# A change to a kernel

A Trainium2 kernel in Tile for eight cores. Each change is traced through the code before it is run; then its result is given, and at the end why.

## The inputs

From the reference program:

~~~python
kernel_name = 'mk_adj_resnorm_d1_adj_r2_5202cc'
~~~

The reference program's inputs, by name, type and shape, before any split over the cores:

~~~text
x: bfloat16 [128, 128, 384]
adj: bfloat16 [128, 128, 128]
L0_gnn_wq: bfloat16 [384, 384]
L0_gnn_bq: bfloat16 [384]
L0_gnn_wk: bfloat16 [384, 384]
L0_gnn_bk: bfloat16 [384]
L0_gnn_wv: bfloat16 [384, 384]
L0_gnn_bv: bfloat16 [384]
L0_gnn_wo: bfloat16 [384, 384]
L0_gnn_bo: bfloat16 [384]
L0_gnn_w1: bfloat16 [384, 1536]
L0_gnn_b1: bfloat16 [1536]
L0_gnn_w2: bfloat16 [1536, 384]
L0_gnn_b2: bfloat16 [384]
L0_gnn_alpha1: bfloat16 [384]
L0_gnn_gamma1: bfloat16 [384]
L0_gnn_alpha2: bfloat16 [384]
L0_gnn_gamma2: bfloat16 [384]
~~~

## The kernel

This version passes the check below.

~~~python
from concourse import bass, mybir
from concourse.libnrt import (
    PhysicalAddress,
    get_dma_mask_from_physical,
    logical_to_physical_core_id,
)
from concourse.masks import make_identity
BF = mybir.dt.bfloat16
F32 = mybir.dt.float32
ACTF = mybir.ActivationFunctionType
ALU = mybir.AluOpType
AX = mybir.AxisListType
ENG = mybir.EngineType
NB = 16
G = 4
NG = NB // G
NL = 2
D = 384
H = 8
DH = 48
FF = 1536
KT = 3
FT = 12
SCALE = DH**-0.5
ROOT_D = D**0.5
def input_shard_spec():
    return {}
def _phys(logical, node):
    return logical_to_physical_core_id(logical, node, trn_type="TRN2")
def kernel(tc, ins, outs):
    nc = tc.nc
    V, S, P, T = nc.vector, nc.scalar, nc.gpsimd, nc.tensor
    out = outs[0]
    w = {k[7:]: v for k, v in ins.items() if k.startswith("L0_gnn_")}
    x_in, adj_in = ins["x"], ins["adj"]
    import contextlib
    with contextlib.ExitStack() as es:
        cst = es.enter_context(tc.sbuf_pool(name="cst", bufs=1))
        big = es.enter_context(tc.sbuf_pool(name="big", bufs=2))
        wk2 = es.enter_context(tc.sbuf_pool(name="wk2", bufs=2))
        sm = es.enter_context(tc.sbuf_pool(name="sm", bufs=8))
        ps = es.enter_context(tc.psum_pool(name="ps", bufs=8))
        def bank(name="bank"):
            return ps.tile([128, 512], F32, name=name, tag="bank")
        def half(tile):
            return tile[:].bitcast(BF)
        rx = cst.tile([128, 7, NL, D], BF, name="rx")
        dpool = es.enter_context(tc.tile_pool(name="dpool", bufs=1, space=bass.MemoryType.DRAM))
        rxd = dpool.tile([7, NB - NL, 128, D], BF, name="rxd")
        res = cst.tile([128, NB, D], BF, name="res")
        x_all = cst.tile([128, NB, D], BF, name="x_all")
        adj_all = cst.tile([128, NB, 128], BF, name="adj_all")
        ident = cst.tile([128, 128], BF, name="ident")
        pid = nc.sync.partition_id()
        def load_x(lo, hi):
            nc.sync.dma_start(out=x_all[:, lo:hi, :],
                              in_=x_in[bass.ds(pid * NB + lo, hi - lo)].rearrange("b p d -> p b d"))
        def load_adj(lo, hi):
            nc.sync.dma_start(out=adj_all[:, lo:hi, :],
                              in_=adj_in[bass.ds(pid * NB + lo, hi - lo)].rearrange("b p d -> p b d"))
        def wload(name, kt, n, eng):
            t = cst.tile([128, kt, n], BF, name=name + "_sb")
            eng.dma_start(out=t[:], in_=w[name].rearrange("(k p) n -> p k n", p=128))
            return t
        vec = cst.tile([28, 128], BF, name="vec")
        V.memset(vec[:], 0.0)
        V.memset(vec[0:1, :].rearrange("o (g c) -> o g c", c=32)[:, :, :16], 1.0)
        warm = cst.tile([128, 512], BF, name="warm")
        V.memset(warm[:], 0.0)
        wqd = wload("wq", KT, D, nc.scalar)
        for i, nme in enumerate(("bq", "bk")):
            lo = 22 + 3 * i
            nc.scalar.dma_start(out=vec[lo : lo + 2, :].rearrange("t (g c) -> t g c", c=32),
                                in_=w[nme].rearrange("(t g e) -> t g e", t=2, e=DH)[:, :, :32])
            nc.scalar.dma_start(out=vec[lo + 2 : lo + 3, :].rearrange("o (g j c) -> o g j c", j=2, c=16),
                                in_=w[nme].rearrange("(o j g e) -> o g j e", o=1, j=2, e=DH)[:, :, :, 32:])
        make_identity(nc, ident[:])
        load_x(0, 2)
        load_x(2, 4)
        wkd = wload("wk", KT, D, nc.sync)
        load_adj(0, 4)
        wv = wload("wv", KT, D, nc.sync)
        nc.sync.dma_start(out=vec[19:22, :], in_=w["bv"].rearrange("(t c) -> t c", c=128))
        wo = wload("wo", KT, D, nc.sync)
        def bcast(name):
            t = cst.tile([128, D], BF, name=name + "_b")
            nc.sync.dma_start(out=t[:], in_=w[name][:].partition_broadcast(128))
            return t
        bo_b = bcast("bo")
        load_x(4, 8)
        load_adj(4, 8)
        nc.sync.dma_start(out=vec[13:16, :], in_=w["alpha1"].rearrange("(t c) -> t c", c=128))
        nc.sync.dma_start(out=vec[16:19, :], in_=w["gamma1"].rearrange("(t c) -> t c", c=128))
        nc.sync.dma_start(out=vec[1:13, :], in_=w["b1"].rearrange("(t c) -> t c", c=128))
        al1_b = bcast("alpha1")
        ga1_b = bcast("gamma1")
        b2_b = bcast("b2")
        w1 = wload("w1", KT, FF, nc.sync)
        load_x(8, 12)
        load_adj(8, 12)
        w2 = wload("w2", FT, D, nc.sync)
        al2_b = bcast("alpha2")
        ga2_b = bcast("gamma2")
        load_x(12, 16)
        load_adj(12, 16)
        mhalf = cst.tile([128, 1], F32, name="mhalf")
        V.memset(mhalf[:], -0.5)
        tick = cst.tile([128, 1], F32, name="tick")
        S.activation(tick[:], mhalf[:], ACTF.Exp)
        wps = bank()
        for _ in range(9):
            T.matmul(wps[:], warm[:, :128], warm[:], start=True, stop=True)
        wqp = cst.tile([128, KT, 3, 128], BF, name="wqp")
        wkp = cst.tile([128, KT, 3, 128], BF, name="wkp")
        def permute(wp, wd):
            src = wd[:].rearrange("p k (h e) -> p k h e", e=DH)
            V.tensor_copy(wp[:, :, 0:2, :].rearrange("p k t (g c) -> p k (t g) c", c=32), src[:, :, :, :32])
            dst = wp[:, :, 2, :].rearrange("p k (g j c) -> p k g j c", j=2, c=16)
            for j in range(2):
                V.tensor_copy(dst[:, :, :, j, :], src[:, :, 4 * j : 4 * j + 4, 32:])
        vtb = cst.tile([128, 28], BF, name="vtb")
        vt = cst.tile([128, 28], F32, name="vt")
        modd = cst.tile([128, 1], F32, name="modd")
        bqs = cst.tile([128, 3], F32, name="bqs")
        def consts_qk():
            tp = bank()
            T.transpose(half(tp)[:, :28], vec[:], ident[:28, :28])
            V.tensor_copy(vt[:, 22:28], half(tp)[:, 22:28])
            V.tensor_copy(vt[:, 0:1], half(tp)[:, 0:1])
            V.tensor_scalar(out=bqs[:], in0=vt[:, 22:25], scalar1=SCALE, scalar2=None, op0=ALU.mult)
            V.tensor_scalar(out=modd[:], in0=vt[:, 0:1], scalar1=-1.0, scalar2=1.0, op0=ALU.mult, op1=ALU.add)
        bo_c = cst.tile([128, D], F32, name="bo_c")
        b1c = cst.tile([128, FT], F32, name="b1c")
        gb_b = cst.tile([128, D], BF, name="gb_b")
        al2_f = cst.tile([128, D], F32, name="al2_f")
        def consts_late():
            tp = bank()
            T.transpose(half(tp)[:, :28], vec[:], ident[:28, :28])
            V.tensor_copy(vtb[:, 19:22], half(tp)[:, 19:22])
            p = bank()
            for k in range(KT):
                T.matmul(p[:, :D], vtb[:, 19 + k : 20 + k].to_broadcast([128, 128]), wo[:, k, :],
                         start=k == 0, stop=k == KT - 1)
            V.tensor_add(bo_c[:], p[:, :D], bo_b[:])
        def consts_ffn():
            tp = bank()
            T.transpose(half(tp)[:, :28], vec[:], ident[:28, :28])
            V.tensor_copy(vtb[:, 1:19], half(tp)[:, 1:19])
            V.tensor_copy(vt[:, 1:19], half(tp)[:, 1:19])
            p2 = bank()
            for f in range(FT):
                for k in range(KT):
                    T.matmul(p2[:, f : f + 1], w1[:, k, f * 128 : (f + 1) * 128], vtb[:, 16 + k : 17 + k],
                             start=k == 0, stop=k == KT - 1)
            V.tensor_add(b1c[:], vt[:, 1:13], p2[:, :FT])
            for k in range(KT):
                V.tensor_scalar(out=w1[:, k, :], in0=w1[:, k, :], scalar1=vt[:, 13 + k : 14 + k], scalar2=None,
                                op0=ALU.mult)
            V.tensor_scalar(out=al2_f[:], in0=al2_b[:], scalar1=ROOT_D, scalar2=None, op0=ALU.mult)
        def inv_root(dst, src, eps):
            P.tensor_scalar(out=dst[:], in0=src, scalar1=eps, scalar2=None, op0=ALU.add)
            P.tensor_tensor(out=dst[:], in0=dst[:], in1=mhalf[:], op=ALU.pow)
        st = {}
        rl_all = cst.tile([128, NB, H], F32, name="rl_all")
        et_all = cst.tile([128, NB, 128], BF, name="et_all")
        vs = []
        for i in range(8):
            v = cst.tile([128, H, DH + 1], BF, name=f"v{i}")
            P.memset(v[:, :, DH : DH + 1], 1.0)
            vs.append(v)
        def stage_ax(g, k):
            d = st.setdefault(g, {})
            if k == 0:
                d["xT"] = big.tile([128, KT, 512], BF, name="xT")
                d["qT"] = big.tile([128, 3, 512], BF, name="qT")
                d["kT"] = big.tile([128, 4, 512], BF, name="kT")
                d["x1T"] = big.tile([128, KT, 512], BF, name="x1T")
            tp = bank("ax")
            for b in range(G):
                T.transpose(half(tp)[:, b * 128 : (b + 1) * 128], x_all[:, g * G + b, k * 128 : (k + 1) * 128],
                            ident[:])
            V.tensor_copy(d["xT"][:, k, :], half(tp)[:, :512])
        def stage_aj(g):
            tp = bank("aj")
            for b in range(G):
                T.transpose(half(tp)[:, b * 128 : (b + 1) * 128], adj_all[:, g * G + b, :], ident[:])
            S.activation(et_all[:, g * G : (g + 1) * G, :].rearrange("p b k -> p (b k)"), half(tp)[:, :512], ACTF.Exp)
        def stage_aq(g, t):
            d = st[g]
            p = bank("aq")
            for k in range(KT):
                T.matmul(p[:], wqp[:, k, t, :], d["xT"][:, k, :], start=k == 0, stop=k == KT - 1)
            S.activation(d["qT"][:, t, :], p[:], ACTF.Identity, bias=bqs[:, t : t + 1], scale=SCALE)
        def stage_ak(g, t):
            d = st[g]
            p = bank("ak")
            for k in range(KT):
                T.matmul(p[:], wkp[:, k, t, :], d["xT"][:, k, :], start=k == 0, stop=k == KT - 1)
            bias = vt[:, 25 + t : 26 + t]
            if t < 2:
                V.tensor_scalar(out=d["kT"][:, t, :], in0=p[:], scalar1=bias, scalar2=None, op0=ALU.add)
            else:
                V.tensor_scalar(out=d["kT"][:, 2, :], in0=p[:], scalar1=bias, scalar2=vt[:, 0:1], op0=ALU.add,
                                op1=ALU.mult)
                V.tensor_scalar(out=d["kT"][:, 3, :], in0=p[:], scalar1=bias, scalar2=modd[:], op0=ALU.add,
                                op1=ALU.mult)
        def stage_av(g, b):
            p = bank("av")
            for k in range(KT):
                T.matmul(p[:, :D], st[g]["xT"][:, k, b * 128 : (b + 1) * 128], wv[:, k, :], start=k == 0,
                         stop=k == KT - 1)
            S.activation(vs[(g * G + b) % 8][:, :, :DH], p[:, :D].rearrange("p (h c) -> p h c", c=DH), ACTF.Copy)
        bt = {}
        def stage_b1(i0):
            d = st[i0 // G]
            sp = [bank("b1") for _ in range(4)]
            for b in range(2):
                cs = slice((i0 + b) % G * 128, ((i0 + b) % G + 1) * 128)
                for j in range(2):
                    for g in range(4):
                        r = slice(32 * g, 32 * g + 32)
                        o = sp[g][:, (b * 2 + j) * 128 : (b * 2 + j + 1) * 128]
                        T.matmul(o, d["kT"][r, j, cs], d["qT"][r, j, cs], start=True, stop=False,
                                 tile_position=(32 * g, 0))
                    for g in range(4):
                        r = slice(32 * g, 32 * g + 32)
                        o = sp[g][:, (b * 2 + j) * 128 : (b * 2 + j + 1) * 128]
                        T.matmul(o, d["kT"][r, 2 + j, cs], d["qT"][r, 2, cs], start=False, stop=True,
                                 tile_position=(32 * g, 0))
            pe = wk2.tile([128, 4, 2, 2, 128], BF, name="pe")
            for g in range(4):
                S.activation(pe[:, g].rearrange("p b j q -> p (b j q)"), sp[g][:], ACTF.Exp)
            for b in range(2):
                pr = wk2.tile([128, 4, 2, 128], BF, name="pr", bufs=4)
                bt[i0 + b] = {"pr": pr}
                V.tensor_tensor(out=pr[:], in0=pe[:, :, b],
                                in1=et_all[:, i0 + b, :].unsqueeze(1).unsqueeze(1).to_broadcast([128, 4, 2, 128]),
                                op=ALU.mult)
        def stage_b2a(i):
            e = bt[i]
            e["xb"] = xb = wk2.tile([128, D], F32, name="xb", bufs=4)
            P.tensor_tensor(out=xb[:], in0=x_all[:, i, :], in1=bo_c[:], op=ALU.add)
            cx = bank("b2a")
            v = vs[i % 8]
            for h in range(H):
                T.matmul(cx[:, h * 49 : (h + 1) * 49], e["pr"][:, h % 4, h // 4, :], v[:, h, :],
                         start=True, stop=True)
            c3 = cx[:, : H * 49].rearrange("p (h c) -> p h c", c=49)
            rl = rl_all[:, i, :]
            V.reciprocal(rl, c3[:, :, DH])
            e["cxn"] = cxn = wk2.tile([128, H, DH], BF, name="cxn")
            V.tensor_tensor(out=cxn[:], in0=c3[:, :, :DH], in1=rl.unsqueeze(2).to_broadcast([128, H, DH]), op=ALU.mult)
        def stage_b2b(i):
            e = bt[i]
            ct = bank("b2b")
            cf = e["cxn"][:].rearrange("p h c -> p (h c)")
            for k in range(KT):
                T.transpose(half(ct)[:, k * 128 : (k + 1) * 128], cf[:, k * 128 : (k + 1) * 128], ident[:])
            e["cT"] = cT = wk2.tile([128, D], BF, name="cT")
            V.tensor_copy(cT[:], half(ct)[:, :D])
        def stage_b3(i):
            e = bt[i]
            ao = bank("b3")
            for k in range(KT):
                T.matmul(ao[:, :D], e["cT"][:, k * 128 : (k + 1) * 128], wo[:, k, :], start=k == 0, stop=k == KT - 1)
            r = wk2.tile([128, D], F32, name="r")
            V.tensor_tensor(out=r[:], in0=ao[:, :D], in1=e["xb"][:], op=ALU.add)
            sq = wk2.tile([128, D], BF, name="sq")
            ss = sm.tile([128, 1], F32, name="ss")
            S.activation(sq[:], r[:], ACTF.Square, accum_out=ss[:])
            rs = sm.tile([128, 1], F32, name="rs")
            inv_root(rs, ss[:], 1e-6 * D)
            e["rn"] = rn = wk2.tile([128, D], BF, name="rn")
            P.tensor_scalar(out=rn[:], in0=r[:], scalar1=rs[:], scalar2=ROOT_D, op0=ALU.mult, op1=ALU.mult)
        def stage_b4(i):
            e, d = bt.pop(i), st[i // G]
            cs = slice(i % G * 128, (i % G + 1) * 128)
            rt = bank("b4")
            for k in range(KT):
                T.transpose(half(rt)[:, k * 128 : (k + 1) * 128], e["rn"][:, k * 128 : (k + 1) * 128], ident[:])
            V.tensor_copy(d["x1T"][:, :, cs], half(rt)[:, :D].rearrange("p (k q) -> p k q", k=KT))
            rr = wk2.tile([128, D], BF, name="rr", bufs=14)
            d["rr", i] = rr
            P.tensor_tensor(out=rr[:], in0=e["rn"][:], in1=al1_b[:], op=ALU.mult)
            P.tensor_tensor(out=rr[:], in0=rr[:], in1=gb_b[:], op=ALU.add)
        def stage_c(g, f):
            d = st[g]
            if f == 0:
                d["hT"] = big.tile([128, FT, 512], BF, name="hT")
            p = bank("cc")
            for k in range(KT):
                T.matmul(p[:], w1[:, k, f * 128 : (f + 1) * 128], d["x1T"][:, k, :], start=k == 0, stop=k == KT - 1)
            S.activation(d["hT"][:, f, :], p[:], ACTF.Silu, bias=b1c[:, f : f + 1])
        def stage_d(i):
            d = st[i // G]
            cs = slice(i % G * 128, (i % G + 1) * 128)
            y = bank("dd")
            for f in range(FT):
                T.matmul(y[:, :D], d["hT"][:, f, cs], w2[:, f, :], start=f == 0, stop=f == FT - 1)
            xg = wk2.tile([128, D], BF, name="xg")
            V.tensor_tensor(out=xg[:], in0=x_all[:, i, :], in1=ga2_b[:], op=ALU.add)
            s = wk2.tile([128, D], F32, name="s")
            V.tensor_tensor(out=s[:], in0=y[:, :D], in1=d["rr", i][:], op=ALU.add)
            sq = wk2.tile([128, D], BF, name="sq")
            ss = sm.tile([128, 1], F32, name="ss")
            S.activation(sq[:], s[:], ACTF.Square, accum_out=ss[:])
            rs = sm.tile([128, 1], F32, name="rs")
            inv_root(rs, ss[:], 1e-6 * D)
            z = wk2.tile([128, D], BF, name="z")
            V.scalar_tensor_tensor(out=z[:], in0=s[:], scalar=rs[:], in1=al2_f[:], op0=ALU.mult, op1=ALU.mult)
            u = wk2.tile([128, D], BF, name="u")
            V.tensor_tensor(out=u[:], in0=z[:], in1=xg[:], op=ALU.add)
            bs = sm.tile([128, 6], F32, name="bs")
            V.bn_stats(out=bs[:], in_=u[:])
            mv = sm.tile([128, 2], F32, name="mv")
            V.bn_aggr(out=mv[:], in_=bs[:])
            rs3 = sm.tile([128, 1], F32, name="rs3")
            inv_root(rs3, mv[:, 1:2], 1e-5)
            V.tensor_scalar(out=res[:, i, :], in0=u[:], scalar1=mv[:, 0:1], scalar2=rs3[:], op0=ALU.subtract,
                            op1=ALU.mult)
        chunks = [(0, 4), (4, 8), (8, 12), (12, 14), (14, 16)]
        def landing(r, lo, hi):
            if lo >= NB - NL:
                return rx[:, r, lo - NB + NL : hi - NB + NL, :]
            return rxd[r, lo:hi].rearrange("b p d -> p b d")
        def landed(lo, hi):
            return rx[:, :, lo - NB + NL : hi - NB + NL, :] if lo >= NB - NL else rxd[:, lo:hi]
        def send(cc, c):
            lo, hi = chunks[c]
            for arm in tc.SwitchCoreId([ENG.Pool], n=256):
                rank, node = arm.logical % 8, arm.node_id_4
                base = arm.logical - rank
                if rank:
                    dst = _phys(base, node)
                    pa = PhysicalAddress.from_phys(dst, node_id=node)
                    cc.remote_dma(landing(rank - 1, lo, hi), res[:, lo:hi, :], remote_sem=cc.sems[c], pid=pa.pnc,
                                  routing_id=pa.rid, dma_engine_mask=get_dma_mask_from_physical(int(arm) % 128, dst))
                else:
                    n = sum(bin(get_dma_mask_from_physical(_phys(base + r, node), int(arm) % 128)).count("1")
                            for r in range(1, 8))
                    cc.wait_entry_barrier(synchronizes=[])
                    cc.wait_inc(cc.sems[c], n, acquire=[landed(lo, hi)])
        def store(c):
            lo, hi = chunks[c]
            for arm in tc.SwitchCoreId([ENG.SP], n=256):
                if arm.logical % 8 == 0:
                    nc.sync.dma_start(out=out[lo:hi].rearrange("b p d -> p b d"), in_=res[:, lo:hi, :])
                    for r in range(1, 8):
                        nc.sync.dma_start(out=out[r * NB + lo : r * NB + hi].rearrange("b p d -> p b d"),
                                          in_=landing(r - 1, lo, hi))
        with tc.collective(replica_groups=[list(range(8))], shared_outs=[rx[:], rxd[:]], sems=len(chunks)) as cc:
            send_after = {hi - 1: c for c, (lo, hi) in enumerate(chunks)}
            def dd(i):
                if 0 <= i < NB:
                    stage_d(i)
                    if i in send_after:
                        send(cc, send_after[i])
            with contextlib.nullcontext():
                for k in range(KT):
                    stage_ax(0, k)
                permute(wqp, wqd)
                consts_qk()
                permute(wkp, wkd)
                for t in range(3):
                    stage_aq(0, t)
                    stage_ak(0, t)
                stage_aj(0)
                for b in range(G):
                    stage_av(0, b)
                fa = {"x": stage_ax, "j": stage_aj, "k": stage_ak, "q": stage_aq, "v": stage_av}
                slot_a = {2: [("k", 0)], 4: [("q", 0)], 5: [("k", 1)], 7: [("q", 1)], 8: [("k", 2)], 10: [("q", 2)]}
                for g in range(NG + 2):
                    def next_a(*units):
                        if g + 1 < NG:
                            for u in units:
                                fa[u[0]](g + 1, *u[1:])
                    next_a(("j",))
                    if g < NG:
                        stage_b1(g * G)
                    next_a(("x", 0), ("x", 1), ("x", 2))
                    if g < NG:
                        stage_b1(g * G + 2)
                    next_a(("v", 0), ("v", 1), ("v", 2), ("v", 3))
                    if g == 0:
                        consts_late()
                    if g == 1:
                        consts_ffn()
                    for s in range(FT):
                        if g == 0 and s == 3:
                            V.tensor_add(gb_b[:], ga1_b[:], b2_b[:])
                        if 0 <= g - 1 < NG:
                            stage_c(g - 1, s)
                        if s % 3 == 0:
                            dd((g - 2) * G + s // 3)
                        if g < NG:
                            for n in range(G):
                                i, o = g * G + n, s - 2 * n
                                if o == 0:
                                    stage_b2a(i)
                                if o == 1:
                                    stage_b2b(i)
                                if o == 2:
                                    stage_b3(i)
                                if o == 4:
                                    stage_b4(i)
                        next_a(*slot_a.get(s, []))
            for c in range(len(chunks)):
                store(c)
~~~

## The check

Each version is built for the chip and then run in the instruction-level simulator with its race detector on. The run must end, and the outputs must be finite and agree with the reference within bounds. A version can fail by a data race, a semaphore race, a deadlock, NaN or inf, wrong values, a read of memory that it has not written, or a refusal by the build. The simulator fills memory that was never written with NaN and refuses most reads of bytes that still belong to an earlier tile. Tile gives a tile its slot at its first write; tiles of one tag take their slots in the order in which the code first writes them, while other ready work may be reordered; a deadlock over slots is found when the kernel is built.

## Change 1, to the kernel above

~~~diff
--- before.py
+++ after.py
@@ -62,17 +62,19 @@
             t = cst.tile([128, kt, n], BF, name=name + "_sb")
             eng.dma_start(out=t[:], in_=w[name].rearrange("(k p) n -> p k n", p=128))
             return t
-        vec = cst.tile([28, 128], BF, name="vec")
-        V.memset(vec[:], 0.0)
-        V.memset(vec[0:1, :].rearrange("o (g c) -> o g c", c=32)[:, :, :16], 1.0)
+        vq = cst.tile([7, 128], BF, name="vq")
+        vo = cst.tile([3, 128], BF, name="vo")
+        vf = cst.tile([18, 128], BF, name="vf")
+        V.memset(vq[0:1, :], 0.0)
+        V.memset(vq[0:1, :].rearrange("o (g c) -> o g c", c=32)[:, :, :16], 1.0)
         warm = cst.tile([128, 512], BF, name="warm")
         V.memset(warm[:], 0.0)
         wqd = wload("wq", KT, D, nc.scalar)
         for i, nme in enumerate(("bq", "bk")):
-            lo = 22 + 3 * i
-            nc.scalar.dma_start(out=vec[lo : lo + 2, :].rearrange("t (g c) -> t g c", c=32),
+            lo = 1 + 3 * i
+            nc.scalar.dma_start(out=vq[lo : lo + 2, :].rearrange("t (g c) -> t g c", c=32),
                                 in_=w[nme].rearrange("(t g e) -> t g e", t=2, e=DH)[:, :, :32])
-            nc.scalar.dma_start(out=vec[lo + 2 : lo + 3, :].rearrange("o (g j c) -> o g j c", j=2, c=16),
+            nc.scalar.dma_start(out=vq[lo + 2 : lo + 3, :].rearrange("o (g j c) -> o g j c", j=2, c=16),
                                 in_=w[nme].rearrange("(o j g e) -> o g j e", o=1, j=2, e=DH)[:, :, :, 32:])
         make_identity(nc, ident[:])
         load_x(0, 2)
@@ -80,7 +82,7 @@
         wkd = wload("wk", KT, D, nc.sync)
         load_adj(0, 4)
         wv = wload("wv", KT, D, nc.sync)
-        nc.sync.dma_start(out=vec[19:22, :], in_=w["bv"].rearrange("(t c) -> t c", c=128))
+        nc.sync.dma_start(out=vo[:], in_=w["bv"].rearrange("(t c) -> t c", c=128))
         wo = wload("wo", KT, D, nc.sync)
         def bcast(name):
             t = cst.tile([128, D], BF, name=name + "_b")
@@ -89,9 +91,9 @@
         bo_b = bcast("bo")
         load_x(4, 8)
         load_adj(4, 8)
-        nc.sync.dma_start(out=vec[13:16, :], in_=w["alpha1"].rearrange("(t c) -> t c", c=128))
-        nc.sync.dma_start(out=vec[16:19, :], in_=w["gamma1"].rearrange("(t c) -> t c", c=128))
-        nc.sync.dma_start(out=vec[1:13, :], in_=w["b1"].rearrange("(t c) -> t c", c=128))
+        nc.sync.dma_start(out=vf[12:15, :], in_=w["alpha1"].rearrange("(t c) -> t c", c=128))
+        nc.sync.dma_start(out=vf[15:18, :], in_=w["gamma1"].rearrange("(t c) -> t c", c=128))
+        nc.sync.dma_start(out=vf[0:12, :], in_=w["b1"].rearrange("(t c) -> t c", c=128))
         al1_b = bcast("alpha1")
         ga1_b = bcast("gamma1")
         b2_b = bcast("b2")
@@ -112,50 +114,54 @@
             T.matmul(wps[:], warm[:, :128], warm[:], start=True, stop=True)
         wqp = cst.tile([128, KT, 3, 128], BF, name="wqp")
         wkp = cst.tile([128, KT, 3, 128], BF, name="wkp")
-        def permute(wp, wd):
+        def permute(wp, wd, copy):
             src = wd[:].rearrange("p k (h e) -> p k h e", e=DH)
-            V.tensor_copy(wp[:, :, 0:2, :].rearrange("p k t (g c) -> p k (t g) c", c=32), src[:, :, :, :32])
+            copy(wp[:, :, 0:2, :].rearrange("p k t (g c) -> p k (t g) c", c=32), src[:, :, :, :32])
             dst = wp[:, :, 2, :].rearrange("p k (g j c) -> p k g j c", j=2, c=16)
             for j in range(2):
-                V.tensor_copy(dst[:, :, :, j, :], src[:, :, 4 * j : 4 * j + 4, 32:])
-        vtb = cst.tile([128, 28], BF, name="vtb")
-        vt = cst.tile([128, 28], F32, name="vt")
+                copy(dst[:, :, :, j, :], src[:, :, 4 * j : 4 * j + 4, 32:])
+        vtq = cst.tile([128, 7], F32, name="vtq")
+        vto = cst.tile([128, 3], BF, name="vto")
+        vtf = cst.tile([128, 18], F32, name="vtf")
+        vtg = cst.tile([128, 3], BF, name="vtg")
         modd = cst.tile([128, 1], F32, name="modd")
         bqs = cst.tile([128, 3], F32, name="bqs")
+        def columns(rows, n):
+            tp = bank()
+            T.transpose(half(tp)[:, :n], rows[:], ident[:n, :n])
+            return half(tp)
         def consts_qk():
-            tp = bank()
-            T.transpose(half(tp)[:, :28], vec[:], ident[:28, :28])
-            V.tensor_copy(vt[:, 22:28], half(tp)[:, 22:28])
-            V.tensor_copy(vt[:, 0:1], half(tp)[:, 0:1])
-            V.tensor_scalar(out=bqs[:], in0=vt[:, 22:25], scalar1=SCALE, scalar2=None, op0=ALU.mult)
-            V.tensor_scalar(out=modd[:], in0=vt[:, 0:1], scalar1=-1.0, scalar2=1.0, op0=ALU.mult, op1=ALU.add)
+            tp = columns(vq, 7)
+            V.tensor_copy(vtq[:], tp[:, :7])
+            V.tensor_scalar(out=bqs[:], in0=vtq[:, 1:4], scalar1=SCALE, scalar2=None, op0=ALU.mult)
+            V.tensor_scalar(out=modd[:], in0=vtq[:, 0:1], scalar1=-1.0, scalar2=1.0, op0=ALU.mult, op1=ALU.add)
         bo_c = cst.tile([128, D], F32, name="bo_c")
         b1c = cst.tile([128, FT], F32, name="b1c")
         gb_b = cst.tile([128, D], BF, name="gb_b")
         al2_f = cst.tile([128, D], F32, name="al2_f")
         def consts_late():
-            tp = bank()
-            T.transpose(half(tp)[:, :28], vec[:], ident[:28, :28])
-            V.tensor_copy(vtb[:, 19:22], half(tp)[:, 19:22])
+            tp = columns(vo, 3)
+            V.tensor_copy(vto[:], tp[:, :3])
             p = bank()
             for k in range(KT):
-                T.matmul(p[:, :D], vtb[:, 19 + k : 20 + k].to_broadcast([128, 128]), wo[:, k, :],
+                T.matmul(p[:, :D], vto[:, k : k + 1].to_broadcast([128, 128]), wo[:, k, :],
                          start=k == 0, stop=k == KT - 1)
             V.tensor_add(bo_c[:], p[:, :D], bo_b[:])
         def consts_ffn():
-            tp = bank()
-            T.transpose(half(tp)[:, :28], vec[:], ident[:28, :28])
-            V.tensor_copy(vtb[:, 1:19], half(tp)[:, 1:19])
-            V.tensor_copy(vt[:, 1:19], half(tp)[:, 1:19])
+            tp = columns(vf, 18)
+            V.tensor_copy(vtf[:], tp[:, :18])
+            V.tensor_copy(vtg[:], tp[:, 15:18])
             p2 = bank()
             for f in range(FT):
                 for k in range(KT):
-                    T.matmul(p2[:, f : f + 1], w1[:, k, f * 128 : (f + 1) * 128], vtb[:, 16 + k : 17 + k],
+                    T.matmul(p2[:, f : f + 1], w1[:, k, f * 128 : (f + 1) * 128], vtg[:, k : k + 1],
                              start=k == 0, stop=k == KT - 1)
-            V.tensor_add(b1c[:], vt[:, 1:13], p2[:, :FT])
-            for k in range(KT):
-                V.tensor_scalar(out=w1[:, k, :], in0=w1[:, k, :], scalar1=vt[:, 13 + k : 14 + k], scalar2=None,
+            V.tensor_add(b1c[:], vtf[:, 0:12], p2[:, :FT])
+            for k in range(KT):
+                V.tensor_scalar(out=w1[:, k, :], in0=w1[:, k, :], scalar1=vtf[:, 12 + k : 13 + k], scalar2=None,
                                 op0=ALU.mult)
+        def consts_gb():
+            V.tensor_add(gb_b[:], ga1_b[:], b2_b[:])
             V.tensor_scalar(out=al2_f[:], in0=al2_b[:], scalar1=ROOT_D, scalar2=None, op0=ALU.mult)
         def inv_root(dst, src, eps):
             P.tensor_scalar(out=dst[:], in0=src, scalar1=eps, scalar2=None, op0=ALU.add)
@@ -186,23 +192,25 @@
                 T.transpose(half(tp)[:, b * 128 : (b + 1) * 128], adj_all[:, g * G + b, :], ident[:])
             S.activation(et_all[:, g * G : (g + 1) * G, :].rearrange("p b k -> p (b k)"), half(tp)[:, :512], ACTF.Exp)
         def stage_aq(g, t):
-            d = st[g]
-            p = bank("aq")
-            for k in range(KT):
-                T.matmul(p[:], wqp[:, k, t, :], d["xT"][:, k, :], start=k == 0, stop=k == KT - 1)
-            S.activation(d["qT"][:, t, :], p[:], ACTF.Identity, bias=bqs[:, t : t + 1], scale=SCALE)
+            stage_aq_evac(g, t, stage_qk(g, t, wqp))
         def stage_ak(g, t):
-            d = st[g]
-            p = bank("ak")
-            for k in range(KT):
-                T.matmul(p[:], wkp[:, k, t, :], d["xT"][:, k, :], start=k == 0, stop=k == KT - 1)
-            bias = vt[:, 25 + t : 26 + t]
+            stage_ak_evac(g, t, stage_qk(g, t, wkp))
+        def stage_qk(g, t, wp):
+            p = bank("qk")
+            for k in range(KT):
+                T.matmul(p[:], wp[:, k, t, :], st[g]["xT"][:, k, :], start=k == 0, stop=k == KT - 1)
+            return p
+        def stage_aq_evac(g, t, p):
+            S.activation(st[g]["qT"][:, t, :], p[:], ACTF.Identity, bias=bqs[:, t : t + 1], scale=SCALE)
+        def stage_ak_evac(g, t, p):
+            kT = st[g]["kT"]
+            bias = vtq[:, 4 + t : 5 + t]
             if t < 2:
-                V.tensor_scalar(out=d["kT"][:, t, :], in0=p[:], scalar1=bias, scalar2=None, op0=ALU.add)
+                V.tensor_scalar(out=kT[:, t, :], in0=p[:], scalar1=bias, scalar2=None, op0=ALU.add)
             else:
-                V.tensor_scalar(out=d["kT"][:, 2, :], in0=p[:], scalar1=bias, scalar2=vt[:, 0:1], op0=ALU.add,
+                V.tensor_scalar(out=kT[:, 2, :], in0=p[:], scalar1=bias, scalar2=vtq[:, 0:1], op0=ALU.add,
                                 op1=ALU.mult)
-                V.tensor_scalar(out=d["kT"][:, 3, :], in0=p[:], scalar1=bias, scalar2=modd[:], op0=ALU.add,
+                V.tensor_scalar(out=kT[:, 3, :], in0=p[:], scalar1=bias, scalar2=modd[:], op0=ALU.add,
                                 op1=ALU.mult)
         def stage_av(g, b):
             p = bank("av")
@@ -355,54 +363,48 @@
                     stage_d(i)
                     if i in send_after:
                         send(cc, send_after[i])
+            first = """S0 v0 v1 S2 v2 v3 X0 X1 X2 late a0 a1 K0 a2 a3 Q0 b0 b1 K1 b2 b3 Q1 o0 o1 gb K2 o2 o3 Q2 J
+                V0 V1 n0 n1 V2 V3 n2 n3"""
+            steady = """J S0 X0 X1 X2 S2 V0 V1 d0 ffn c0 a0 c1 K0 b0 a1 c2 o0 d1 b1 Q0 c3 o1 n0 a2 c4 K1 b2 d2 c5 o2 n1
+                a3 Q1 c6 b3 c7 K2 o3 d3 n2 c8 Q2 c9 V2 c10 V3 n3 c11"""
+            def run(g, order):
+                fa = {"X": stage_ax, "J": lambda g, _: stage_aj(g), "K": stage_ak, "Q": stage_aq, "V": stage_av}
+                fb = {"S": stage_b1, "a": stage_b2a, "b": stage_b2b, "o": stage_b3, "n": stage_b4}
+                for u in order.split():
+                    if u == "late":
+                        consts_late()
+                    elif u == "gb":
+                        consts_gb()
+                    elif u == "ffn":
+                        if g == 1:
+                            consts_ffn()
+                    else:
+                        f, n = u[0], int(u[1:] or 0)
+                        if f in fa and 0 <= g + 1 < NG:
+                            fa[f](g + 1, n)
+                        if f in fb and 0 <= g < NG:
+                            fb[f](g * G + n)
+                        if f == "v":
+                            stage_av(g, n)
+                        if f == "c" and 0 <= g - 1 < NG:
+                            stage_c(g - 1, n)
+                        if f == "d" and 0 <= g - 2 < NG:
+                            dd((g - 2) * G + n)
             with contextlib.nullcontext():
                 for k in range(KT):
                     stage_ax(0, k)
-                permute(wqp, wqd)
+                permute(wqp, wqd, V.tensor_copy)
+                permute(wkp, wkd, S.copy)
+                p0, p1 = stage_qk(0, 0, wqp), stage_qk(0, 1, wqp)
                 consts_qk()
-                permute(wkp, wkd)
+                stage_aq_evac(0, 0, p0)
+                stage_aq_evac(0, 1, p1)
+                stage_aq(0, 2)
+                stage_aj(0)
                 for t in range(3):
-                    stage_aq(0, t)
                     stage_ak(0, t)
-                stage_aj(0)
-                for b in range(G):
-                    stage_av(0, b)
-                fa = {"x": stage_ax, "j": stage_aj, "k": stage_ak, "q": stage_aq, "v": stage_av}
-                slot_a = {2: [("k", 0)], 4: [("q", 0)], 5: [("k", 1)], 7: [("q", 1)], 8: [("k", 2)], 10: [("q", 2)]}
-                for g in range(NG + 2):
-                    def next_a(*units):
-                        if g + 1 < NG:
-                            for u in units:
-                                fa[u[0]](g + 1, *u[1:])
-                    next_a(("j",))
-                    if g < NG:
-                        stage_b1(g * G)
-                    next_a(("x", 0), ("x", 1), ("x", 2))
-                    if g < NG:
-                        stage_b1(g * G + 2)
-                    next_a(("v", 0), ("v", 1), ("v", 2), ("v", 3))
-                    if g == 0:
-                        consts_late()
-                    if g == 1:
-                        consts_ffn()
-                    for s in range(FT):
-                        if g == 0 and s == 3:
-                            V.tensor_add(gb_b[:], ga1_b[:], b2_b[:])
-                        if 0 <= g - 1 < NG:
-                            stage_c(g - 1, s)
-                        if s % 3 == 0:
-                            dd((g - 2) * G + s // 3)
-                        if g < NG:
-                            for n in range(G):
-                                i, o = g * G + n, s - 2 * n
-                                if o == 0:
-                                    stage_b2a(i)
-                                if o == 1:
-                                    stage_b2b(i)
-                                if o == 2:
-                                    stage_b3(i)
-                                if o == 4:
-                                    stage_b4(i)
-                        next_a(*slot_a.get(s, []))
+                run(0, first)
+                for g in range(1, NG + 2):
+                    run(g, steady)
             for c in range(len(chunks)):
                 store(c)
~~~

### Trace

1. The diff, hunk by hunk:
 - `vec` [28,128] becomes `vq` [7,128], `vo` [3,128], `vf` [18,128], with new row numbers for every bias DMA. Only `vq` row 0 is memset.
 - `permute` takes a `copy` argument. `vt`/`vtb` become `vtq`, `vto`, `vtf`, `vtg`. `columns` does a transpose into a tag "bank" tile.
 - `consts_gb` takes the `gb_b` add and the `al2_f` scale.
 - `stage_aq`/`stage_ak` split into `stage_qk` plus evacuations.
 - The loop becomes two order strings interpreted by `run`. The prelude is reordered, and `wkp` is permuted by `S.copy`.
 - Collective, send and store code is untouched.

2. Is every row of the new tiles written before its transpose?
 - For `vq`, `lo = 1 + 3 * i` gives 1 and 4. Rows lo..lo+1 are written as 4 groups of 32 = 128 columns, and row lo+2 as 4·2·16 = 128. Row 0 gets `V.memset(vq[0:1, :], 0.0)` and then the ones. Rows 0..6 are complete.
 - `vo[:]` takes 384 = 3·128 elements.
 - `vf` gets 0:12 (b1, 1536 = 12·128), 12:15 and 15:18. All 18 rows are covered, so no NaN remains.

3. Do the columns match?
 - `bqs` reads `vtq[:, 1:4]`, which is bq. `bias = vtq[:, 4 + t : 5 + t]` reads 4, 5, 6, which is bk. The mask is column 0.
 - `vtf[:, 0:12]` is b1 and `vtf[:, 12 + k : 13 + k]` is alpha1. `vtg` copies `tp[:, 15:18]`, gamma1.
 - bv is `vto[:, k : k + 1]`.
 - All agree with the row numbers of step 2.

4. Is an odd transpose count harmful?
 - `columns(vq, 7)` and `columns(vo, 3)` write 7 and 3 bf16 slots. The Trainium skill (PSUM page) says a 2-byte transpose writes slot pairs as 4-byte words and pairs a last lone slot with zero.
 - The start is offset 0, so pairs (0,1), (2,3), (4,5) are aligned words, and slot 6 lands in the low half of word 3 with zero above it. Slot 7 belongs to the same fresh bank tile, and only `tp[:, :7]` is read. For n=3 the same holds.
 - `tp[:, 15:18]` starts at byte 30. The PSUM page allows a read at a multiple of the element size, and 30 is a multiple of 2.
 - The destinations are SBUF, and fp32 pointer scalars come from `vtq`/`vtf`. The values are right. Whether the builder has a separate check on odd counts is not printed.

5. Is `S.copy` legal here? It reads `wkd` in SBUF and writes `wkp` in SBUF, both bf16, with a partition dim and up to three free dims (k, h, c). ScalarE reads and writes SBUF and performs plain copies. Two j copies plus the first fill t = 0, 1 and 2 of `wkp` completely, before `stage_ak(0, t)`.

6. Prelude: `p0, p1` hold two banks. `columns(vq, 7)` takes a third and releases it after the `vtq` copy, then the evacuations read `bqs`. With eight banks nothing is cyclic. `qT` t = 0, 1, 2, `et_all` group 0 and `kT` 0..3 are written before S0.

7. `run(0, first)`, with `n = int(u[1:] or 0)`:
 - "J" gives n = 0, and the lambda drops it.
 - S0 and S2 write pr 0..3 in four slots. v0..v3 fill `vs[0..3]` before a0.
 - "late" writes `bo_c` before a0's `xb`.
 - X0..X2 create `st[1]` before K0. K, Q, J and V of group 1 all occur before run 1, V filling `vs[4..7]`.
 - "gb" writes `gb_b` before n0 and `al2_f` before any d. The retained `al2_f` line now belongs to the body of `consts_gb`.

8. Slots: a0 a1 K0 a2 a3 Q0 b0 places four `cxn` writes before b0, with two slots. Does this deadlock?
 - The write of cxn2 waits for b0's three transposes of cxn0. Those need cxn0 (ready) and a bank after cx2, cx3 and Q0's bank in first-write order.
 - cx2 and cx3 need only `pr` and `vs`. Q0 drains through ScalarE. Two banks stay held out of eight, so ct0 and ct1 are obtained, and cxn2 and cxn3 follow.

9. Likewise b0 b1 b2 b3 precede o0 with two `cT` slots.
 - cT2 waits for o0's matmuls on cT0. ct2 and ct3 hold two banks, Q1 drains, and ao0 gets one. `xb` has four slots for four live tiles. No cycle.

10. o0 o1 o2 o3 precede n0 with two `rn` slots.
 - rn2 waits for n0's transposes and for GpSimd's `rr` multiply on rn0, which is also GpSimd work.
 - If GpSimd were issued strictly in code order, rn2 would sit ahead of that multiply. But rn2 has no slot, and ready work may pass it. n0 needs rn0, a bank, `x1T`, an `rr` slot and `gb_b`.
 - r2 and r3 occupy both `r` slots, freed by rn2 and rn3; no later `r` is needed to reach n0. ao2 and ao3 release once r2 and r3 are written. `ss`/`rs` have eight slots.
 - Q2, J, V0 and V1 banks drain without `rn`: K, Q and V of group 1 write tiles with free slots. So n0 and n1 proceed, then rn2 and rn3.
 - No same-tag inversion blocks it: n0 first-writes no `rn` tile, and its `rr` is the first of fourteen.

11. Steady, middle trip g = 2:
 - `et_all` group 3 is written; S0 and S2 read group 2, written in run 1. V0..V3 of group 3 write `vs[4..7]`, whose a-readers ran in run 1; the a's of run 2 read `vs[0..3]`.
 - `cxn`: a0 b0 a1 b1 a2 b2 a3 b3, at most two live. `rn`: o0 o1 n0 o2 n1 o3 n2 n3, at most two live.
 - `rr`: group 0, group 1 and at most four of group 2 make 12, below 14.
 - `hT` of groups 0 and 1 fill two slots. c0..c11 appear in rising order, so f == 0 creates `hT` first. `x1T` of group 1 is read while group 2's is written, in two slots.

12. g = 1: "ffn" precedes c0, so `b1c` and the in-place scaled `w1` are ready; its matmuls read the unscaled `w1` first, an ordering Tile tracks. No d runs. g = 4: c of group 3, d of group 2; the S/a/b/o/n and J/X/K/Q/V units are gated off. g = 5: d0..d3 give tiles 12..15 only. Every `dd(i)` runs once, ascending, so the sends follow tiles 3, 7, 11, 13 and 15 as before, with unchanged semaphores.

13. Space: the new constants add well under 1 KiB per partition to a total near 191 KiB, against about 208 KiB usable.

14. Weighing: indices, coverage and orders close. The riskiest new access is the four-ahead `rn` tiles in `first`, closed by n0 depending only on rn0 and free slots. Second is the odd transpose, closed by its offset-0 start and the read limited to `[:, :n]`. An unprinted builder check on odd counts, or slot trouble, is the remaining doubt. The forecast is a pass.

Verdict before the run: it passes the check (chance of passing: 80 in 100).

### Result

The version passed the check.

## Why change 1 passed

A near version read memory that it had not written, or went out of bounds:

~~~text
concourse.bass_interp.WorkerFailure: Worker process crashed during simulation: 1 (exit code 1), 2 (exit code 1), 3 (exit code 1), 4 (exit code 1), 5 (exit code 1), 6 (exit code 1), 7 (exit code 1), 8 (exit code 1)
Worker 1 raised RuntimeError: Attempt to read data for sbuf tensor b1c_194 (id: 38) accessed memory that's uninitialized
(The other workers' errors are in this exception's `raised`, and on stderr.)
~~~

From that version to this one:

~~~diff
--- before.py
+++ after.py
@@ -366,5 +366,5 @@
             first = """S0 v0 v1 S2 v2 v3 X0 X1 X2 late a0 a1 K0 a2 a3 Q0 b0 b1 K1 b2 b3 Q1 o0 o1 gb K2 o2 o3 Q2 J
                 V0 V1 n0 n1 V2 V3 n2 n3"""
-            steady = """J S0 X0 X1 X2 S2 V0 V1 d0 c0 a0 ffn c1 K0 b0 a1 c2 o0 d1 b1 Q0 c3 o1 n0 a2 c4 K1 b2 d2 c5 o2 n1
+            steady = """J S0 X0 X1 X2 S2 V0 V1 d0 ffn c0 a0 c1 K0 b0 a1 c2 o0 d1 b1 Q0 c3 o1 n0 a2 c4 K1 b2 d2 c5 o2 n1
                 a3 Q1 c6 b3 c7 K2 o3 d3 n2 c8 Q2 c9 V2 c10 V3 n3 c11"""
             def run(g, order):
~~~

The order strings now decide when `late`, `gb` and `ffn` write their constants, and for `ffn` the fragile place is the first trip that runs `stage_c`, g = 1. `consts_ffn` is the only writer of `b1c`, through `V.tensor_add(b1c[:], vtf[:, 0:12], p2[:, :FT])`, and the only code that scales `w1` by alpha1. `stage_c` reads both: `w1` in its matmuls and `bias=b1c[:, f : f + 1]` in its Silu.

In this version `steady` has `d0 ffn c0`, and `run` executes the units in string order. Under `if g == 1:` the write of `b1c` is therefore traced before the first read.

The near version had `d0 c0 a0 ffn c1`. There c0 of g = 1 read `b1c` before any instruction had written it. Tile orders a read after writes already traced, so a later write cannot supply it. The message names exactly that tensor: `b1c_194` "accessed memory that's uninitialized". It does not name the reading instruction; the only reader of `b1c` in the code is the Silu, and c0 is the only one placed ahead of `ffn`.

The same move also ran c0's matmuls on unscaled `w1`, a value error that the run stopped short of showing.

In the kernel before the change, `if g == 1: consts_ffn()` stood ahead of the `for s in range(FT)` loop, which gave the same protection.

On a chip. No chip run of this version is shown, and a pass in the simulator leaves that open.

The trace in hindsight. The forecast was right. Step 12 decided it: "ffn" precedes c0, so `b1c` and the scaled `w1` are ready, which is the very line the near version breaks. The final ranking named `rn` and the odd transpose instead as riskiest.

Step 10's "no later `r` is needed to reach n0" holds for the `first` string, since r2 and r3 are the last. 

Step 13's "near 191 KiB" is given without a sum, and step 10's claim that ready work may pass rn2 rests on the stated scheduling rule. The pass settles, for the build and the simulator, the doubts left open on transposes of 7 and 3 rows and on the slots.

To carry over. When a loop with constants prepared ahead of it is rewritten as an order string, find for each constant its single writer and the first unit that reads it on the first active trip, and check that the writer stands earlier in the string.
